# A change to a kernel

A Trainium2 kernel in raw Bass for eight cores. Each change is traced through the code before it is run; then its result is given, and at the end why.

## The inputs

From the reference program:

~~~python
kernel_name = 'mk_recurrent_d1_jaxref_1024_415e88'
~~~

The reference program's inputs, by name, type and shape, before any split over the cores:

~~~text
L0_attn_x: float32 [8, 4096, 1024]
L0_attn_W_qkv: float32 [1024, 3072]
L0_attn_b_qkv: float32 [3072]
L0_attn_ln_w: float32 [1024]
L0_attn_ln_b: float32 [1024]
L0_ffn_wqkv: float32 [2, 1024, 1536]
L0_ffn_q_scale: float32 [2, 64]
L0_ffn_k_scale: float32 [2, 64]
L0_ffn_wo: float32 [2, 512, 1024]
L0_ffn_ln_g: float32 [2, 1024]
L0_ffn_ln_b: float32 [2, 1024]
L0_ffn_w1: float32 [2, 1024, 5460]
L0_ffn_b1: float32 [2, 5460]
L0_ffn_w2: float32 [2, 2730, 1024]
L0_ffn_b2: float32 [2, 1024]
~~~

## The kernel

This version passes the check below. Parts that the changes do not touch are left out, as marked.

~~~python
import numpy as np
import ml_dtypes
import concourse.bass as bass
import concourse.mybir as mybir
from concourse.bass_utils import run_bass_kernel_spmd
from contextlib import ExitStack
F32 = mybir.dt.float32
BF16 = mybir.dt.bfloat16
AF = mybir.ActivationFunctionType
ALU = mybir.AluOpType
AX = mybir.AxisListType
NT = 4096
D = 1024
NKC = 8
WIN = 512
NW = NT // WIN
HEADS = 8
DH = 64
HID = 2730
PAIRS = 22
NTC = 8
NSTEP = 2 * NW
BF = ml_dtypes.bfloat16
def _host_consts():
# ... lines 25 to 27 left out
    half = np.arange(0, DH, 2, dtype=np.float64)
# ... lines 29 to 32 left out
    base = (half + 0.4 * DH) / (1.4 * DH)
    power = (t - NT // 2) / float(WIN // 2)
    scale = base[None, :] ** power[:, None]
    scale = np.concatenate([scale, scale], axis=-1)
# ... lines 37 to 41 left out
    jj = np.arange(128)[:, None]
# ... lines 43 to 45 left out
    past = np.where(jj >= r, 1.0, 0.0)
    fut = np.where(jj <= r, 1.0, 0.0)
    c["mask_pf"] = np.concatenate([past, fut], axis=1).astype(BF)
    c["eps_col"] = np.full((128, 1), 1.0e-5, np.float32)
    return c
# ... lines 51 to 57 stand in the diff
                                                         (128, D)))
    p["bqv_bc"] = rep(bq[2048:3072])
    p["lnw_bc"] = rep(inputs["L0_attn_ln_w"])
    p["lnb_bc"] = rep(inputs["L0_attn_ln_b"])
    wqkv = np.asarray(inputs["L0_ffn_wqkv"], np.float32)
    p["wqkv"] = np.ascontiguousarray(
# ... lines 64 to 125 left out
def fill_edges(n):
    per = [80 // (4 * nch(n))] * (4 * nch(n)) if 0 <= n < NSTEP else []
# ... lines 128 to 130 left out
        e.append(e[-1] + x)
    return e
# ... lines 133 to 143 stand in the diff
    dr = {}
# ... lines 145 to 151 stand in the diff
        ("qk_sc", [128, 2 * 4 * DH], F32), ("cols", [128, NCOLS], F32),
        ("ident_bf", [128, 128], BF16), ("ones_mean", [128, 128], BF16),
        ("tabs", [NW, 128, 4 * 4 * DH], F32),
        ("mask_band", [128, 384], F32), ("mask_pf", [128, 256], BF16),
        ("eps_col", [128, 1], F32),
    ]:
# ... lines 158 to 165 stand in the diff
        return nc.alloc_sbuf_tensor_at(name, shape, dtype, offset=base + off)
    def sem(name):
        return es.enter_context(nc.semaphore(name))
    yl = at("yl", [128, 4, NT], BF16, 0)
    yh = at("yh", [128, 4, NW, WIN + 1], BF16, 32768)
    o = 65600
    ident = at("ident", [128, 128], BF16, o)
    ones_m = at("ones_m", [128, 128], BF16, o + 256)
    mask_pf = at("c_mask_pf", [128, 256], BF16, o + 512)
    eps = at("c_eps", [128, 1], F32, o + 1024)
# ... lines 176 to 180 left out
    p2 = o + 3968
    R2 = p2
    W = [at(f"W{i}", [128, 8, 512], BF16, R2 + 8192 * i) for i in range(2)]
# ... lines 184 to 212 left out
    junk = at("p1junk", [128, D], BF16, o)
    xn_sb = [at(f"p1xn{i}", [128, D], BF16, o + 2048 + 2048 * i) for i in range(4)]
    x_sb = [at(f"p1x{i}", [128, D], F32, o + 10240 + 4096 * i) for i in range(8)]
    st = {nm: at(f"p1{nm}", [128, 32], F32, o + 43008 + 128 * i)
          for i, nm in enumerate(("s1", "s2", "nm", "m2", "var", "nb"))}
    ps2 = ExitStack()
# ... lines 219 to 260 stand in the diff
    d_c1 = [sem(f"d_c1{i}") for i in range(6)]
    d_c2 = [sem(f"d_c2{i}") for i in range(2)]
    d_wo = sem("d_wo")
    d_x = [sem(f"d_x{i}") for i in range(8)]
    p1_sq, p1_s1, p1_var, p1_ex, p1_nb, p1_xn, p1_tr, p1_ev = [
        sem(n) for n in ("p1_sq", "p1_s1", "p1_var", "p1_ex", "p1_nb", "p1_xn", "p1_tr", "p1_ev")]
    d_W = [sem(f"d_W{i}") for i in range(2)]
    d_tab = sem("d_tab")
    d_w1 = [sem(f"d_w1{i}") for i in range(4)]
    d_w2 = [sem(f"d_w2{i}") for i in range(2)]
    (pe_a, pe_t, pe_w1, pe_s, pe_pv, pe_wo, pe_st, pe_w2) = [sem(n) for n in (
        "pe_a", "pe_t", "pe_w1", "pe_s", "pe_pv", "pe_wo", "pe_st", "pe_w2")]
    (a_sq, a_cp, a_v, a_rs, a_ge, a_ex, a_dn, a_ysq, a_ln, a_h2) = [sem(n) for n in (
        "a_sq", "a_cp", "a_v", "a_rs", "a_ge", "a_ex", "a_dn", "a_ysq", "a_ln", "a_h2")]
    (v_ss, v_mx, v_ra, v_qn, v_tr, v_ff, v_mk, v_o, v_y, v_yc, v_ln, v_e, v_f, v_c0) = [
# ... lines 276 to 291 stand in the diff
    def flat(t):
        a = t[:]
        if len(a.shape) == 2:
            return a
        if len(a.shape) == 3:
# ... lines 297 to 306 left out
    def ntok(kc, t0, n):
        return ycur(kc, t0 // WIN, t0 % WIN, n)
# ... lines 309 to 317 left out
    def sp_W(sp, n, r):
# ... lines 319 to 327 left out
        sp.dma_start(out=flat(W[r % 2]), in_=dr["wqks"][n // NW, r]).then_inc(d_W[r % 2], 16)
    def sp_tab(sp, n):
        if n:
            sp.wait_ge(p_t2, n * 16)
        sp.dma_start(out=flat(tab), in_=dr["tabs"][n % NW]).then_inc(d_tab, 16)
    def sp_w1(sp, s, k):
# ... lines 334 to 338 left out
        sp.dma_start(out=flat(w1sl[K % 4]), in_=dr["w1s"][s // NW, k]).then_inc(d_w1[K % 4], 16)
    def sp_w2(sp, s, c):
        C = s * 8 + c
# ... lines 342 to 345 left out
        sp.dma_start(out=flat(w2sl[C % 2]), in_=dr["w2s"][s // NW, c]).then_inc(d_w2[C % 2], 16)
    def sp_prog(sp):
        for it in range(32):
            if it >= 8:
                sp.wait_ge(p1_xn, it - 7)
            sp.dma_start(out=x_sb[it % 8][:], in_=dr["x"][it * 128:(it + 1) * 128, :]
                         ).then_inc(d_x[it % 8], 16)
        sp_W(sp, 0, 0)
# ... lines 354 to 363 stand in the diff
                if s >= 0:
                    for k in range(4, 10):
                        sp_w1(sp, s, k)
# ... lines 367 to 372 stand in the diff
                for c in range(2):
                    sp_w2(sp, s, c)
            if n < NSTEP:
# ... lines 376 to 380 left out
            if n + 1 < NSTEP:
                sp_tab(sp, n + 1)
                sp_W(sp, n + 1, 0)
                sp_W(sp, n + 1, 1)
            if s >= 0:
# ... lines 386 to 425 stand in the diff
        pl.dma_start(out=flat(wo_sb), in_=dr["wo"][l]).then_inc(d_wo, 16)
    def pool_cast(pl, i):
        if i < 3:
            pl.dma_start(out=dr["wqks"][1, i], in_=dr["wqkv"][1, i]).then_inc(d_l1, 16)
        elif i < 9:
            a, b = (i - 3) * 4, min(PAIRS, (i - 2) * 4)
            pl.dma_start(out=dr["w1s"][1, a:b].rearrange("k p f -> (k p) f"),
                         in_=dr["w1"][1, a:b].rearrange("k p f -> (k p) f")).then_inc(d_l1, 16)
        elif i < 11:
            a = (i - 9) * 4
            pl.dma_start(out=dr["w2s"][1, a:a + 4].rearrange("k p f -> (k p) f"),
# ... lines 437 to 445 stand in the diff
        for r in range(3):
            pl.dma_start(out=dr["wqks"][0, r], in_=dr["wqkv"][0, r]).then_inc(d_cq, 16)
        pool_wo(pl, 0)
        for g in range(6):
            a, b = g * 4, min(PAIRS, g * 4 + 4)
            pl.dma_start(out=dr["w1s"][0, a:b].rearrange("k p f -> (k p) f"),
# ... lines 452 to 459 left out
        pl.memset(yh[:, :, 0, 0:1], 0.0).then_inc(ini, 1)
        pl.wait_ge(d_const, NCONST)
        for s in range(-1, NSTEP):
            n = s + 1
            if n >= NSTEP:
                break
# ... lines 466 to 474 stand in the diff
                pl.tensor_tensor(out=tab[:, i], in0=tab[:, i],
                                 in1=qk_sc[:, l, i, :].unsqueeze(1).to_broadcast([128, 4, DH]),
                                 op=ALU.mult).then_inc(p_tab, 1)
            pl.wait_ge(p_tab, 4 * n + 4)
            for i in range(8):
                I = n * 8 + i
                q4 = qc[i % 2][:].rearrange("p (h t c) -> p h t c", t=2, c=32)
# ... lines 482 to 487 left out
                pl.tensor_tensor(out=t1[:].rearrange("p (h d) -> p h d", d=DH),
                                 in0=qc[i % 2][:].rearrange("p (h d) -> p h d", d=DH),
                                 in1=ta.unsqueeze(1).to_broadcast([128, 8, DH]),
                                 op=ALU.mult).then_inc(p_t1, 1)
                for t in range(2):
                    pl.tensor_tensor(out=t4[:, :, t, :], in0=q4[:, :, 1 - t, :],
                                     in1=tb[:, 32 * t:32 * t + 32].unsqueeze(1)
                                     .to_broadcast([128, 8, 32]),
                                     op=ALU.mult).then_inc(p_t2, 1)
            for j, kc in enumerate(LN_POOL):
# ... lines 498 to 501 left out
                if j >= 2:
                    pl.wait_ge(a_h2, n * 8 + LN_ORDER.index(LN_POOL[j - 2]) + 1)
                pl.tensor_tensor(out=e[:], in0=hv(kc, n % NW, 0, 512), in1=rs[:],
                                 op=ALU.mult).then_inc(p_e, 1)
# ... lines 506 to 529 stand in the diff
        if k < 2:
            if s:
                pe.wait_ge(v_yc, s * 8 - 1 if k == 0 else s * 8)
        else:
            pe.wait_ge(v_ff, K - 1)
        for ga in range(2):
            if k == 0 and ga == 1 and s:
                pe.wait_ge(v_yc, s * 8)
            for j, kc in enumerate(LN_ORDER):
                if k == 0 and ga == 0:
                    pe.wait_ge(a_h2, s * 8 + j + 1)
                mm = pe.matmul(out=PS[:, 2 * (k % 2) + ga, :],
                               lhsT=w1sl[K % 4][:, kc, ga * 128:(ga + 1) * 128],
                               rhs=h2n[:, kc, :], start=(j == 0), stop=(j == 7))
            mm.then_inc(pe_w1, 1)
    def pe_unit(pe, n, u):
        r, tt = divmod(u, 4)
# ... lines 547 to 549 left out
        if u == 0:
            pe.wait_ge(a_h2, n * 8)
# ... lines 552 to 557 left out
        for kc in range(NKC):
            mm = pe.matmul(out=PS[:, 4 + u % 3, :], lhsT=hv(kc, w, tt * 128, 128),
                           rhs=W[r % 2][:, kc, :], start=(kc == 0), stop=(kc == NKC - 1))
        mm.then_inc(pe_a, 1)
    def pe_tr(pe, n, i):
        I = n * 8 + i
# ... lines 564 to 566 left out
        for p in range(4):
            mm = pe.matmul(out=PS[:, 7, p * 128:(p + 1) * 128],
# ... lines 569 to 604 left out
    def pe_fill(pe, s, a, b):
        for m in range(a, b):
            c, fk = divmod(m, PAIRS)
            C = s * 8 + c
# ... lines 609 to 633 left out
        for kc in range(NKC):
# ... lines 635 to 640 left out
    def pe_prog(pe):
        pe.wait_ge(d_const, NCONST)
        for it in range(32):
# ... lines 644 to 646 left out
            for kc in range(NKC):
                mm = pe.matmul(out=PS[:, 2 * (it % 4) + kc // 4, (kc % 4) * 128:(kc % 4) * 128 + 128],
                               lhsT=xn_sb[it % 4][:, kc * 128:(kc + 1) * 128], rhs=ident[:],
                               start=True, stop=True)
            mm.then_inc(p1_tr, 1)
# ... lines 652 to 654 left out
        for s in range(-1, NSTEP):
# ... lines 656 to 686 left out
                pe_fill(pe, s, e[J + 2], e[J + 3])
            pe_stats(pe, n)
# ... lines 689 to 755 stand in the diff
            I = n * 8 + u
            act.wait_ge(pe_a, n * 12 + u + 1)
# ... lines 758 to 761 left out
            act.activation(out=sqb[u % 2][:], in_=S, func=AF.Square).then_inc(a_sq, 1)
# ... lines 763 to 765 left out
        else:
            tt = u - 8
# ... lines 768 to 770 left out
            dst = vt[(n % 2) * 4 + tt][:].rearrange("p g (b d) -> p g b d", d=DH)
# ... lines 772 to 774 left out
    def act_rs(act, n, b):
        B = 2 * n + b
        act.wait_ge(v_mx, B + 1)
        act.activation(out=ss[:, b], in_=ss[:, b], func=AF.Ln).then_inc(a_rs, 1)
        act.wait_ge(a_rs, 2 * B + 1)
        act.activation(out=ss[:, b], in_=ss[:, b], func=AF.Exp, scale=-0.5).then_inc(a_rs, 1)
    def act_pair(act, s, k):
# ... lines 782 to 785 left out
        act.activation(out=gel[k % 2][:], in_=PS[:, 2 * (k % 2), :], func=AF.Gelu,
                       bias=b1_c(s // NW, 0, k)).then_inc(a_ge, 1)
    def act_chunk(act, n, j):
# ... lines 789 to 797 left out
        act.activation(out=pT[(p % 2) * 5 + ci][:, :, a:e], in_=PS[:, b:b + 2, a:e], func=AF.Exp,
                       bias=negm[:, n // NW:n // NW + 1], scale=8.0).then_inc(a_ex, 1)
# ... lines 800 to 812 left out
        for kc in range(NKC):
# ... lines 814 to 824 left out
        for j, kc in enumerate(LN_ORDER):
# ... lines 826 to 837 left out
    def act_prog(act):
        act.wait_ge(d_const, NCONST)
        act.wait_ge(ini, 12)
        act.mul(out=negm[:], in_=negm[:], mul=-8.0).then_inc(ini, 1)
        for g in range(9):
            if g < 8:
                for it in range(4 * g, 4 * g + 4):
# ... lines 845 to 847 left out
                    act.activation(out=junk[:], in_=x_sb[it % 8][:], func=AF.Square,
                                   accum_out=st["s2"][:, it:it + 1]).then_inc(p1_sq, 1)
            if g >= 1:
                act.wait_ge(p1_nb, g)
                for it in range(4 * g - 4, 4 * g):
                    if it >= 4:
                        act.wait_ge(p1_tr, it - 3)
                    act.activation(out=xn_sb[it % 4][:], in_=x_sb[it % 8][:], func=AF.Identity,
                                   scale=st["var"][:, it:it + 1], bias=st["nb"][:, it:it + 1]
                                   ).then_inc(p1_xn, 1)
            if g < 8:
                gs = slice(4 * g, 4 * g + 4)
                act.wait_ge(p1_var, 3 * g + 3)
                act.activation(out=st["var"][:, gs], in_=st["var"][:, gs], func=AF.Ln,
                               bias=eps[:]).then_inc(p1_ex, 1)
                act.wait_ge(p1_ex, 2 * g + 1)
                act.activation(out=st["var"][:, gs], in_=st["var"][:, gs], func=AF.Exp,
                               scale=-0.5).then_inc(p1_ex, 1)
        act.wait_ge(ini, 13)
        for s in range(-1, NSTEP):
# ... lines 868 to 879 left out
            for j in range(4 * N):
                p, ci = divmod(j, N)
                act_chunk(act, n, j)
                if p and ci == N - 1:
                    act_den(act, n, p - 1)
# ... lines 885 to 938 stand in the diff
            dve.wait_ge(pe_w1, 2 * K + 2)
            dve.wait_ge(a_ge, K + 1)
            if k == 0 and s:
                dve.wait_ge(pe_w2, s * 8)
            dve.scalar_tensor_tensor(out=ffn[:, k, :], in0=PS[:, 2 * (k % 2) + 1, :],
                                     scalar=b1_c(s // NW, 1, k), in1=gel[k % 2][:],
                                     op0=ALU.add, op1=ALU.mult).then_inc(v_ff, 1)
# ... lines 946 to 992 left out
        (m0, m1), (c0, c1) = chunks_of(n)[ci][2:4]
# ... lines 994 to 1006 left out
    def dve_yc(dve, s, c):
        l, w = divmod(s, NW)
        C = s * 8 + c
# ... lines 1010 to 1016 left out
        kc = LN_DVE[i]
# ... lines 1018 to 1025 left out
    def dve_prog(dve):
# ... lines 1027 to 1037 left out
        for g in range(9):
# ... lines 1039 to 1045 left out
                dve.tensor_scalar(out=st["nm"][:, gs], in0=st["s1"][:, gs], scalar1=-1.0 / D,
                                  scalar2=0.0, op0=ALU.mult, op1=ALU.add).then_inc(p1_var, 1)
                dve.wait_ge(p1_var, 3 * g + 1)
                dve.tensor_mul(out=st["m2"][:, gs], in0=st["nm"][:, gs], in1=st["nm"][:, gs]
                               ).then_inc(p1_var, 1)
                dve.wait_ge(p1_var, 3 * g + 2)
                dve.wait_ge(p1_sq, 4 * g + 4)
                dve.scalar_tensor_tensor(out=st["var"][:, gs], in0=st["s2"][:, gs],
                                         scalar=1.0 / D, in1=st["m2"][:, gs], op0=ALU.mult,
                                         op1=ALU.subtract).then_inc(p1_var, 1)
            if g >= 1:
                for it in range(4 * g - 4, 4 * g):
                    dve.wait_ge(p1_tr, it + 1)
                    w, t0 = it // 4, (it % 4) * 128
                    for hl in range(2):
                        src = PS[:, 2 * (it % 4) + hl, :].rearrange("p (g t) -> p g t", t=128)
                        dst = (yl[:, :, it * 128:it * 128 + 128] if hl == 0
                               else yh[:, :, w, 1 + t0:1 + t0 + 128])
                        ev = dve.tensor_copy(out=dst, in_=src)
# ... lines 1065 to 1074 left out
        c0 = 1
        for s in range(-1, NSTEP):
# ... lines 1077 to 1088 left out
            for j in range(4 * N):
# ... lines 1090 to 1093 left out
                if s >= 0:
                    for c in groups_done(n, j):
                        dve.wait_ge(v_c0, c0)
# ... lines 1097 to 1101 left out
                    dve_yc(dve, s, c)
            dve_o(dve, n, 3)
            if s >= 0:
# ... lines 1105 to 1111 stand in the diff
                dve.tensor_tensor(out=y, in0=y, in1=PS[:, 2 + c % 2, :], op=ALU.add
                                  ).then_inc(v_y, 1)
            if s >= 0:
# ... lines 1115 to 1130 left out
            if s >= 0 and s % NW < NW - 1:
                dve.wait_ge(p_e, n * 3 + 3)
                dve.wait_ge(pe_st, n * 8 + 8)
                dve.wait_ge(v_yc, s * 8 + 8)
                dve_col0(dve, s % NW)
# ... lines 1136 to 1196 stand in the diff
    block.vector(dve_prog)
    block.gpsimd(pool_prog)
# ... lines 1199 to 1206 left out
def kernel(**inputs):
# ... lines 1208 to 1210 left out
    base = {}
# ... lines 1212 to 1223 left out
~~~

## The check

Each version is built for the chip and then run in the instruction-level simulator with its race detector on. The run must end, and the outputs must be finite and agree with the reference within bounds. A version can fail by a data race, a semaphore race, a deadlock, NaN or inf, wrong values, a read of memory that it has not written, or a refusal by the build. The simulator fills memory that was never written with NaN and refuses most reads of bytes that still belong to an earlier tile.

## Change 1, to the kernel above

~~~diff
--- before.py
+++ after.py
@@ -51,7 +51,9 @@
 def _pack_params(inputs):
     p = {}
     p["x_full"] = np.ascontiguousarray(inputs["L0_attn_x"], dtype=np.float32)
-    p["W_qkv"] = np.ascontiguousarray(inputs["L0_attn_W_qkv"], dtype=np.float32)
+    Wq = np.asarray(inputs["L0_attn_W_qkv"], np.float32)
+    p["W_qkv"] = np.ascontiguousarray(
+        Wq.reshape(8, 128, 3, D).transpose(2, 1, 0, 3).reshape(3, 128, 8 * D))
     bq = np.asarray(inputs["L0_attn_b_qkv"], dtype=np.float32)
     p["bqkv_cols"] = np.ascontiguousarray(bq[0:2048].reshape(16, 128).T)
     rep = lambda a: np.ascontiguousarray(np.broadcast_to(np.asarray(a, np.float32).reshape(1, D),
@@ -133,11 +135,20 @@
 def groups_done(n, pos):
     e = fill_edges(n)
     return [c for c in range(8) if e[pos] < 22 * (c + 1) <= e[pos + 1]]
-def nbands(tc):
-    return max(0, tc * 4 - 2)
-def bands(tc):
-    jjs = [j for j in range(tc * 4 - 2, tc * 4 + 2) if 0 <= j < 32]
-    return jjs + ([30, 31] if tc == NTC - 1 else [])
+PV_AT = {}
+S_AT = {}
+for _tc in range(NTC):
+    _tiles = [j for j in range(_tc * 4 - 2, _tc * 4 + 2) if j >= 0] + ([30, 31] if _tc == 7 else [])
+    for _i, _j in enumerate(_tiles):
+        S_AT[_tc * 24 + 17 + _i if _i < 4 else 176 + 4 * _i + 4] = _j
+        PV_AT[(_tc + 1) * 24 + 1 + 4 * _i] = _j
+NG = 9 * 24 + 12
+def last_s(it):
+    g = [G for G, j in PV_AT.items() if j == it][0] + 1
+    return max([j + 1 for G, j in S_AT.items() if G < g])
+def t_before(jj):
+    g = [G for G, j in S_AT.items() if j == jj][0]
+    return max([j + 1 for G, j in PV_AT.items() if G + 1 <= g] + [0])
 def build_program():
     nc = bass.Bass("TRN2", target_bir_lowering=False)
     es = ExitStack()
@@ -145,7 +156,7 @@
     dr["x"] = nc.dram_tensor("x", [NT, D], F32, kind="ExternalInput").ap()
     dr["out"] = nc.dram_tensor("out", [NT, D], F32, kind="ExternalOutput").ap()
     for nm, shp, dt in [
-        ("W_qkv", [D, 3 * D], F32), ("bqkv_cols", [128, 16], F32),
+        ("W_qkv", [3, 128, 8 * D], F32), ("bqkv_cols", [128, 16], F32),
         ("bqv_bc", [128, D], F32), ("lnw_bc", [128, D], F32), ("lnb_bc", [128, D], F32),
         ("wqkv", [2, 3, 128, 4096], F32), ("wo", [2, 128, 4096], F32),
         ("w1", [2, PAIRS, 128, 2048], F32), ("w2", [2, 8, 128, PAIRS * 128], F32),
@@ -158,8 +169,8 @@
         dr[nm] = nc.dram_tensor(nm, shp, dt, kind="ExternalInput").ap()
     dr["w1s"] = nc.dram_tensor("w1s", [2, PAIRS, 128, 2048], BF16, kind="Internal").ap()
     dr["w2s"] = nc.dram_tensor("w2s", [2, 8, 128, PAIRS * 128], BF16, kind="Internal").ap()
-    dr["wqs"] = nc.dram_tensor("wqs", [D, 3 * D], BF16, kind="Internal").ap()
-    dr["xnTd"] = nc.dram_tensor("xnTd", [NKC, 128, NT], BF16, kind="Internal").ap()
+    dr["wqs"] = nc.dram_tensor("wqs", [3, 128, 8 * D], BF16, kind="Internal").ap()
+    dr["xnTd"] = nc.dram_tensor("xnTd", [NTC, 128, NKC, 512], BF16, kind="Internal").ap()
     dr["wqks"] = nc.dram_tensor("wqks", [2, 3, 128, 4096], BF16, kind="Internal").ap()
     base = -(-nc.sbuf_base // 32) * 32
     def at(name, shape, dtype, off):
@@ -219,42 +230,29 @@
     PS = ps2.enter_context(nc.psum_tensor("ps", [128, 8, 512], F32))
     ps2.close()
     ps3s = ExitStack()
-    ps3 = [ps3s.enter_context(nc.psum_tensor(f"ps3_{i}", [128, 512], F32)) for i in range(7)]
-    ps_tb3 = ps3s.enter_context(nc.psum_tensor("ps_tb3", [128, 1024], BF16))
+    for i in range(7):
+        ps3s.enter_context(nc.psum_tensor(f"ps_low{i}", [128, 512], F32))
+    T16 = ps3s.enter_context(nc.psum_tensor("ps_t16", [128, 1024], BF16))
     ps3s.close()
-    p3o = [p2]
-    def sb3(name, shape, dtype):
-        t = at(name, shape, dtype, p3o[0])
-        n = 4 if dtype == F32 else 2
-        for d in shape[1:]:
-            n *= d
-        p3o[0] += -(-n // 32) * 32
-        return t
-    lnw_bc = sb3("lnw_b", [128, 1024], F32)
-    lnb_bc = sb3("lnb_b", [128, 1024], F32)
-    bv_bc = sb3("bv_b", [128, 1024], F32)
-    mask_band = sb3("c_mask_band", [128, 384], F32)
-    bqkv_cols = sb3("c_bqkv_cols", [128, 16], F32)
-    x2_sb = [sb3(f"p3x2_{i}", [128, D], F32) for i in range(4)]
-    junk3 = sb3("p3junk", [128, D], BF16)
-    xnT2 = [[sb3(f"p3xnT{par}_{kc}", [128, 512], BF16) for kc in range(NKC)]
-            for par in range(2)]
-    qT3 = [sb3(f"p3qT{kc}", [128, 768], BF16) for kc in range(NKC)]
-    kT3 = [sb3(f"p3kT{kc}", [128, 768], BF16) for kc in range(NKC)]
-    v3 = [sb3(f"p3v{s}", [128, 1024], BF16) for s in range(8)]
-    wslab = [sb3(f"p3ws{i}", [128, 512], BF16) for i in range(8)]
-    vslab = [sb3(f"p3vs{i}", [128, 1024], BF16) for i in range(3)]
-    sT3 = [sb3(f"p3sT{i}", [128, 384], BF16) for i in range(4)]
-    s_nat = [sb3(f"p3sn{i}", [128, 1024], BF16) for i in range(2)]
-    t_half = sb3("p3th", [128, 512], BF16)
-    tmp3 = sb3("p3tmp", [128, 512], BF16)
-    g_sb = sb3("p3g", [128, 1024], BF16)
-    sg_sb = sb3("p3sg", [128, 1024], BF16)
-    out_sb = [sb3(f"p3out{i}", [128, D], F32) for i in range(2)]
-    osq = [sb3(f"osq{i}", [128, 1], F32) for i in range(2)]
-    orow = {nm: sb3(f"p3o{nm}", [128, 1], F32)
-            for nm in ("s1", "s1b", "mean", "m2", "var")}
-    assert base + p3o[0] <= nc.sbuf_usable_end
+    W3 = at("W3", [128, 3, NKC, D], BF16, R2)
+    xnT = [at(f"xnT{i}", [128, NKC, 512], BF16, R2 + 49152 + 8192 * i) for i in range(2)]
+    qT3 = at("qT3", [128, NKC, 768], BF16, R2 + 65536)
+    assert R2 + 77824 == o
+    kT3 = at("kT3", [128, NKC, 768], BF16, o)
+    v3 = [at(f"v3_{i}", [128, D], BF16, o + 12288 + 2048 * i) for i in range(8)]
+    sT3 = [at(f"sT3_{i}", [128, 384], BF16, o + 28672 + 768 * i if i < 5 else 65600 + 256)
+           for i in range(6)]
+    lnw_bc = at("lnw_b", [128, D], F32, o + 32512)
+    lnb_bc = at("lnb_b", [128, D], F32, o + 36608)
+    bv_bc = at("bv_b", [128, D], F32, o + 40704)
+    x2 = [at(f"x2_{i}", [128, D], F32, o + 44800 + 4096 * i) for i in range(3)]
+    sn = [at(f"sn{i}", [128, D], BF16, o + 57088 + 2048 * i) for i in range(2)]
+    g_sb = [at(f"g_sb{i}", [128, D], BF16, o + 61184 + 2048 * i) for i in range(2)]
+    ost = {nm: [at(f"o{nm}{i}", [128, 1], F32, 65600 + 1120 + 64 * i2 + 32 * i) for i in range(2)]
+           for i2, nm in enumerate(("s1", "s2", "mean", "m2", "var"))}
+    assert base + o + 65280 <= nc.sbuf_usable_end
+    mask_band = at("c_mask_band", [128, 384], F32, 65600 + 1664)
+    bqkv_cols = at("c_bqkv_cols", [128, 16], F32, 65600 + 3712)
     d_const, ini, d_spill, d_l1, d_wqs = [
         sem(n) for n in ("d_const", "ini", "d_spill", "d_l1", "d_wqs")]
     d_cq = sem("d_cq")
@@ -276,16 +274,15 @@
         sem(n) for n in ("v_ss", "v_mx", "v_ra", "v_qn", "v_tr", "v_ff", "v_mk", "v_o", "v_y",
                          "v_yc", "v_ln", "v_e", "v_f", "v_c0")]
     (p_tab, p_t1, p_t2, p_e, p_f) = [sem(n) for n in ("p_tab", "p_t1", "p_t2", "p_e", "p_f")]
-    d_row3 = sem("d_row3")
+    d_row3, d_mb = sem("d_row3"), sem("d_mb")
+    d_W3 = [sem(f"d_W3{i}") for i in range(3)]
     d_xn3 = [sem(f"d_xn3{i}") for i in range(2)]
-    d_x2 = [sem(f"d_x2{i}") for i in range(4)]
-    d_ws = [sem(f"d_ws{i}") for i in range(8)]
-    d_v3 = [sem(f"d_v3{i}") for i in range(3)]
-    d_out = [sem(f"d_out{i}") for i in range(2)]
-    (pe_q3, a_q3, pe_v3, v_v3, pe_bs, v_sT, pe_o3, a_os, ln_o, v_th, p_m3, p_a3,
-     pe_tb, a_si, v_sg, v_out) = [sem(n) for n in (
-         "pe_q3", "a_q3", "pe_v3", "v_v3", "pe_bs", "v_sT", "pe_o3", "a_os", "ln_o",
-         "v_th", "p_m3", "p_a3", "pe_tb", "a_si", "v_sg", "v_out")]
+    d_x2 = [sem(f"d_x2{i}") for i in range(3)]
+    d_out = [sem(f"d_out{i}") for i in range(3)]
+    (pe_q3, a_q3, v_v3, pe_bs, v_sT, pe_o3, v_s1, a_s2, v_st, a_st, v_sn, p_m3, p_a3,
+     pe_tb, a_si, v_out) = [sem(n) for n in (
+         "pe_q3", "a_q3", "v_v3", "pe_bs", "v_sT", "pe_o3", "v_s1", "a_s2", "v_st", "a_st",
+         "v_sn", "p_m3", "p_a3", "pe_tb", "a_si", "v_out")]
     CONSTS = [(ident, "ident_bf"), (ones_m, "ones_mean"), (mask_pf, "mask_pf"),
               (eps, "eps_col"), (cols, "cols"), (qk_sc, "qk_sc")]
     NCONST = 16 * len(CONSTS)
@@ -354,10 +351,11 @@
         sp_W(sp, 0, 1)
         sp_tab(sp, 0)
         sp.wait_ge(p1_ev, 32)
-        for kc in range(4):
-            sp.dma_start(out=dr["xnTd"][kc], in_=yl[:, kc, :]).then_inc(d_spill, 16)
-            sp.dma_start(out=dr["xnTd"][4 + kc].rearrange("p (w t) -> p w t", w=NW),
-                         in_=yh[:, kc, :, 1:WIN + 1]).then_inc(d_spill, 16)
+        for w in range(NW):
+            sp.dma_start(out=dr["xnTd"][w, :, 0:4, :], in_=yl[:, :, w * WIN:(w + 1) * WIN]
+                         ).then_inc(d_spill, 16)
+            sp.dma_start(out=dr["xnTd"][w, :, 4:8, :], in_=yh[:, :, w, 1:WIN + 1]
+                         ).then_inc(d_spill, 16)
         for s in range(-1, NSTEP):
             n = s + 1
             if n < NSTEP:
@@ -367,6 +365,19 @@
                 sp_W(sp, n, 2)
                 if n == NW:
                     sp.wait_ge(d_l1, 16 * 11)
+            else:
+                sp.wait_ge(a_h2, NSTEP * 8)
+                sp.wait_ge(d_spill, 256)
+                sp.wait_ge(d_wqs, 48)
+                sp.dma_start(out=W3[:, 0].rearrange("p k f -> p (k f)"), in_=dr["wqs"][0]
+                             ).then_inc(d_W3[0], 16)
+                for i in range(2):
+                    sp.dma_start(out=xnT[i][:], in_=dr["xnTd"][i]).then_inc(d_xn3[i], 16)
+                sp.dma_start(out=mask_band[:], in_=dr["mask_band"]).then_inc(d_mb, 16)
+                sp.dma_start(out=bqkv_cols[:], in_=dr["bqkv_cols"]).then_inc(d_mb, 16)
+                for r in range(1, 3):
+                    sp.dma_start(out=W3[:, r].rearrange("p k f -> p (k f)"), in_=dr["wqs"][r]
+                                 ).then_inc(d_W3[r], 16)
             if s >= 0:
                 for k in range(10 if n < NSTEP else 4, PAIRS):
                     sp_w1(sp, s, k)
@@ -386,40 +397,29 @@
                 for c in range(6, 8):
                     sp_w2(sp, s, c)
         sp.wait_ge(v_yc, 128)
-        sp.wait_ge(d_wqs, 128)
-        sp.wait_ge(d_row3, 80)
-        for kc in range(1, NKC, 2):
-            sp.dma_start(out=xnT2[0][kc][:], in_=dr["xnTd"][kc, :, 0:512]
-                         ).then_inc(d_xn3[0], 16)
-        for tc in range(NTC):
-            for g in range(4):
-                for kc in range(NKC):
-                    n = tc * 32 + g * 8 + kc
-                    if n >= 8:
-                        sp.wait_ge(pe_q3, n - 7)
-                    sp.dma_start(out=wslab[kc][:],
-                                 in_=dr["wqs"][kc * 128:(kc + 1) * 128, g * 512:(g + 1) * 512]
-                                 ).then_inc(d_ws[kc], 16)
-            for n in range(tc * 16, tc * 16 + 16):
-                if n >= 3:
-                    sp.wait_ge(pe_v3, n - 2)
-                kc = n % 8
-                sp.dma_start(out=vslab[n % 3][:],
-                             in_=dr["wqs"][kc * 128:(kc + 1) * 128, 2048:3072]
-                             ).then_inc(d_v3[n % 3], 16)
-            if tc + 1 < NTC:
-                if tc >= 1:
-                    sp.wait_ge(pe_v3, tc * 16)
-                for kc in range(1, NKC, 2):
-                    sp.dma_start(out=xnT2[(tc + 1) % 2][kc][:],
-                                 in_=dr["xnTd"][kc, :, (tc + 1) * 512:(tc + 2) * 512]
-                                 ).then_inc(d_xn3[(tc + 1) % 2], 16)
-            for it in bands(tc):
-                sp.wait_ge(v_out, it + 1)
-                sp.dma_start(out=dr["out"][it * 128:(it + 1) * 128, :], in_=out_sb[it % 2][:]
-                             ).then_inc(d_out[it % 2], 16)
-        sp.wait_ge(d_out[0], 16 * 16)
-        sp.wait_ge(d_out[1], 16 * 16)
+        for t, nm in [(bv_bc, "bqv_bc"), (lnw_bc, "lnw_bc"), (lnb_bc, "lnb_bc")]:
+            sp.dma_start(out=t[:], in_=dr[nm]).then_inc(d_row3, 16)
+        for it in range(3):
+            sp.dma_start(out=x2[it][:], in_=dr["x"][it * 128:(it + 1) * 128, :]
+                         ).then_inc(d_x2[it], 16)
+        for G in range(NG):
+            tc, g = divmod(G, 24)
+            if g == 4 and 1 <= tc < NTC - 1:
+                sp.wait_ge(pe_q3, tc * 24)
+                sp.dma_start(out=xnT[(tc + 1) % 2][:], in_=dr["xnTd"][tc + 1]
+                             ).then_inc(d_xn3[(tc + 1) % 2], 16)
+            it = PV_AT.get(G - 9)
+            if it is not None:
+                sp.wait_ge(v_out, 2 * it + 2)
+                sp.dma_start(out=dr["out"][it * 128:(it + 1) * 128, :], in_=x2[it % 3][:]
+                             ).then_inc(d_out[it % 3], 16)
+            it = PV_AT.get(G - 12)
+            if it is not None and it + 3 < 32:
+                sp.wait_ge(d_out[it % 3], 16 * (it // 3 + 1))
+                sp.dma_start(out=x2[it % 3][:], in_=dr["x"][(it + 3) * 128:(it + 4) * 128, :]
+                             ).then_inc(d_x2[it % 3], 16)
+        for i in range(3):
+            sp.wait_ge(d_out[i], 16 * len(range(i, 32, 3)))
     def pool_wo(pl, l):
         if l:
             pl.wait_ge(pe_wo, 64)
@@ -437,9 +437,7 @@
                          in_=dr["w2"][1, a:a + 4].rearrange("k p f -> (k p) f")
                          ).then_inc(d_l1, 16)
         else:
-            kc = i - 11
-            pl.dma_start(out=dr["wqs"][kc * 128:(kc + 1) * 128, :],
-                         in_=dr["W_qkv"][kc * 128:(kc + 1) * 128, :]).then_inc(d_wqs, 16)
+            pl.dma_start(out=dr["wqs"][i - 11], in_=dr["W_qkv"][i - 11]).then_inc(d_wqs, 16)
     def pool_prog(pl):
         for t, nm in CONSTS:
             pl.dma_start(out=flat(t), in_=dr[nm]).then_inc(d_const, 16)
@@ -466,9 +464,9 @@
             l = n // NW
             if n == NW:
                 pool_wo(pl, 1)
-            if 1 <= n <= 10:
+            if 1 <= n <= 7:
                 pool_cast(pl, 2 * n - 2)
-                if 2 * n - 1 < 19:
+                if 2 * n - 1 < 14:
                     pool_cast(pl, 2 * n - 1)
             pl.wait_ge(d_tab, 16 * (n + 1))
             for i in range(4):
@@ -506,24 +504,14 @@
                 pl.wait_ge(p_e, J + 1)
                 pl.tensor_tensor(out=e[:], in0=e[:], in1=nb[:], op=ALU.subtract
                                  ).then_inc(p_f, 1)
-        pl.wait_ge(v_yc, 128)
-        for t, nm in [(lnw_bc, "lnw_bc"), (lnb_bc, "lnb_bc"), (bv_bc, "bqv_bc"),
-                      (mask_band, "mask_band"), (bqkv_cols, "bqkv_cols")]:
-            pl.dma_start(out=t[:], in_=dr[nm]).then_inc(d_row3, 16)
-        pl.wait_ge(d_row3, 80)
+        pl.wait_ge(d_row3, 48)
         for it in range(32):
-            for half in range(2):
-                n = it * 2 + half
-                hs = slice(half * 512, (half + 1) * 512)
-                pl.wait_ge(v_th, n + 1)
-                if n:
-                    pl.wait_ge(p_a3, n)
-                pl.tensor_mul(out=tmp3[:], in0=t_half[:], in1=lnw_bc[:, hs]).then_inc(p_m3, 1)
-                pl.wait_ge(p_m3, n + 1)
-                if it >= 2:
-                    pl.wait_ge(v_sg, it - 1)
-                pl.tensor_add(out=s_nat[it % 2][:, hs], in0=tmp3[:], in1=lnb_bc[:, hs]
-                              ).then_inc(p_a3, 1)
+            pl.wait_ge(v_sn, it + 1)
+            pl.tensor_tensor(out=sn[it % 2][:], in0=sn[it % 2][:], in1=lnw_bc[:], op=ALU.mult
+                             ).then_inc(p_m3, 1)
+            pl.wait_ge(p_m3, it + 1)
+            pl.tensor_tensor(out=sn[it % 2][:], in0=sn[it % 2][:], in1=lnb_bc[:], op=ALU.add
+                             ).then_inc(p_a3, 1)
     def pe_pair(pe, s, k):
         K = s * PAIRS + k
         pe.wait_ge(d_w1[K % 4], 16 * (K // 4 + 1))
@@ -689,67 +677,77 @@
             if s >= 0:
                 pe_fill(pe, s, e[J + 3], e[J + 4])
         pe.wait_ge(v_yc, 128)
-        pe.wait_ge(d_row3, 80)
-        for tc in range(NTC):
-            xnT = xnT2[tc % 2]
-            pe.wait_ge(d_xn3[tc % 2], 128 * (tc // 2 + 1))
-            for g in range(4):
-                if g == 0 and tc:
-                    pe.wait_ge(v_v3, tc * 8)
-                if g:
-                    pe.wait_ge(a_q3, (tc * 4 + g) * 16)
+        for G in range(NG):
+            tc, g = divmod(G, 24)
+            if tc < NTC:
+                pe_proj(pe, tc, g)
+            if G in PV_AT:
+                pe_pv3(pe, PV_AT[G])
+            if G - 1 in PV_AT:
+                pe_t3(pe, PV_AT[G - 1])
+            if G in S_AT:
+                pe_s3(pe, S_AT[G])
+    def pe_proj(pe, tc, g):
+        r, m = divmod(g, 8)
+        n = tc * 24 + g
+        if m == 0 and tc == 0:
+            pe.wait_ge(d_W3[r], 16)
+        if g == 0:
+            pe.wait_ge(d_xn3[tc % 2], 16 * (tc // 2 + 1))
+        if n >= 3:
+            tcp, gp = divmod(n - 3, 24)
+            if gp < 16:
+                pe.wait_ge(a_q3, tcp * 16 + gp + 1)
+            else:
+                pe.wait_ge(v_v3, tcp * 8 + gp - 15)
+        for kc in range(NKC):
+            if r < 2:
+                mm = pe.matmul(out=PS[:, n % 3, :], lhsT=W3[:, r, kc, m * 128:(m + 1) * 128],
+                               rhs=xnT[tc % 2][:, kc, :], start=(kc == 0), stop=(kc == NKC - 1))
+            else:
+                mm = pe.matmul(out=PS[:, n % 3, :],
+                               lhsT=xnT[tc % 2][:, kc, (m // 2) * 128:(m // 2) * 128 + 128],
+                               rhs=W3[:, 2, kc, (m % 2) * 512:(m % 2) * 512 + 512],
+                               start=(kc == 0), stop=(kc == NKC - 1))
+        mm.then_inc(pe_q3, 1)
+    def pe_s3(pe, jj):
+        nb3 = min(3, 32 - jj)
+        b0 = jj % 6
+        first = min(nb3, 6 - b0)
+        pe.wait_ge(a_q3, 16 * (min(jj + 2, 31) // 4 + 1))
+        if jj:
+            pe.wait_ge(v_sT, jj)
+        if t_before(jj):
+            pe.wait_ge(a_si, t_before(jj))
+        for c0, c1, q0 in ((0, first, b0), (first, nb3, 0)):
+            if c0 < c1:
                 for kc in range(NKC):
-                    pe.wait_ge(d_ws[kc], 16 * (tc * 4 + g + 1))
-                    for mi in range(4):
-                        mm = pe.matmul(out=ps3[mi][:], lhsT=wslab[kc][:, mi * 128:(mi + 1) * 128],
-                                       rhs=xnT[kc][:], start=(kc == 0), stop=(kc == NKC - 1))
-                    mm.then_inc(pe_q3, 1)
-            for wv in range(2):
-                if wv == 0:
-                    pe.wait_ge(a_q3, (tc * 4 + 4) * 16)
-                else:
-                    pe.wait_ge(v_v3, tc * 8 + 4)
-                for kc in range(NKC):
-                    n = tc * 16 + wv * 8 + kc
-                    pe.wait_ge(d_v3[n % 3], 16 * (n // 3 + 1))
-                    for tt in (wv * 2, wv * 2 + 1):
-                        for half in range(2):
-                            mm = pe.matmul(out=ps3[(tt % 2) * 2 + half][:],
-                                           lhsT=xnT[kc][:, tt * 128:(tt + 1) * 128],
-                                           rhs=vslab[n % 3][:, half * 512:(half + 1) * 512],
-                                           start=(kc == 0), stop=(kc == NKC - 1))
-                    mm.then_inc(pe_v3, 1)
-            for jj in bands(tc):
-                W = min(384, NT - jj * 128)
-                if jj:
-                    pe.wait_ge(v_sT, jj)
-                for bi in range((W + 127) // 128):
-                    ib = jj + bi
-                    for kc in range(NKC):
-                        mm = pe.matmul(out=ps3[4][:, bi * 128:bi * 128 + 128],
-                                       lhsT=kT3[kc][:, (jj % 6) * 128:(jj % 6) * 128 + 128],
-                                       rhs=qT3[kc][:, (ib % 6) * 128:(ib % 6) * 128 + 128],
-                                       start=(kc == 0), stop=(kc == NKC - 1))
-                mm.then_inc(pe_bs, 1)
-                if jj:
-                    pe.wait_ge(v_th, jj * 2)
-                pe.wait_ge(v_sT, jj + 1)
-                pe.wait_ge(v_v3, tc * 8 + 8)
-                jts = [j for j in range(jj - 2, jj + 1) if j >= 0]
-                for half in range(2):
-                    for i, j2 in enumerate(jts):
-                        off = (jj - j2) * 128
-                        mm = pe.matmul(out=ps3[5 + half][:], lhsT=sT3[j2 % 4][:, off:off + 128],
-                                       rhs=v3[j2 % 8][:, half * 512:(half + 1) * 512],
-                                       start=(i == 0), stop=(i == len(jts) - 1))
-                mm.then_inc(pe_o3, 1)
-                if jj:
-                    pe.wait_ge(a_si, jj)
-                for kc in range(NKC):
-                    tr = pe.transpose(out=ps_tb3[:, kc * 128:(kc + 1) * 128],
-                                      in_=ntok(kc, jj * 128, 128),
-                                      identity=ident[:])
-                tr.then_inc(pe_tb, 1)
+                    mm = pe.matmul(out=PS[:, 7, c0 * 128:c1 * 128],
+                                   lhsT=kT3[:, kc, b0 * 128:b0 * 128 + 128],
+                                   rhs=qT3[:, kc, q0 * 128:(q0 + c1 - c0) * 128],
+                                   start=(kc == 0), stop=(kc == NKC - 1))
+        mm.then_inc(pe_bs, 1)
+    def pe_pv3(pe, it):
+        jts = [j for j in range(it - 2, it + 1) if j >= 0]
+        pe.wait_ge(v_sT, it + 1)
+        pe.wait_ge(v_v3, 2 * it + 2)
+        if it >= 2:
+            pe.wait_ge(v_sn, it - 1)
+        for half in range(2):
+            for i, j in enumerate(jts):
+                mm = pe.matmul(out=PS[:, 3 + 2 * (it % 2) + half, :],
+                               lhsT=sT3[j % 6][:, (it - j) * 128:(it - j) * 128 + 128],
+                               rhs=v3[j % 8][:, half * 512:(half + 1) * 512],
+                               start=(i == 0), stop=(i == len(jts) - 1))
+        mm.then_inc(pe_o3, 1)
+    def pe_t3(pe, it):
+        if it:
+            pe.wait_ge(a_si, it)
+        pe.wait_ge(v_sT, last_s(it))
+        for kc in range(NKC):
+            tr = pe.transpose(out=T16[:, kc * 128:(kc + 1) * 128], in_=ntok(kc, it * 128, 128),
+                              identity=ident[:])
+        tr.then_inc(pe_tb, 1)
     def act_unit(act, n, u):
         S = PS[:, 4 + u % 3, :]
         if u < 8:
@@ -885,54 +883,47 @@
             act_den(act, n, 3)
             act_ln(act, n)
         act.wait_ge(v_yc, 128)
-        act.wait_ge(d_row3, 80)
-        for kc in range(0, NKC, 2):
-            act.dma_start(out=xnT2[0][kc][:], in_=dr["xnTd"][kc, :, 0:512]).then_inc(d_xn3[0], 16)
-        for tc in range(NTC):
-            for g in range(4):
-                act.wait_ge(pe_q3, tc * 32 + g * 8 + 8)
-                if nbands(tc) and g == 0:
-                    act.wait_ge(pe_bs, nbands(tc))
-                for mi in range(4):
-                    m = g * 4 + mi
-                    dst = qT3[m] if m < 8 else kT3[m - 8]
-                    for q4 in range(4):
-                        cb = (tc * 4 + q4) % 6
-                        act.activation(out=dst[:, cb * 128:(cb + 1) * 128],
-                                       in_=ps3[mi][:, q4 * 128:(q4 + 1) * 128],
-                                       func=AF.Identity, bias=bqkv_cols[:, m:m + 1]
-                                       ).then_inc(a_q3, 1)
-            if tc + 1 < NTC:
-                act.wait_ge(pe_v3, max(1, tc) * 16)
-                for kc in range(0, NKC, 2):
-                    act.dma_start(out=xnT2[(tc + 1) % 2][kc][:],
-                                  in_=dr["xnTd"][kc, :, (tc + 1) * 512:(tc + 2) * 512]
-                                  ).then_inc(d_xn3[(tc + 1) % 2], 16)
-            for it in bands(tc):
-                if it >= 4:
-                    act.wait_ge(v_out, it - 3)
-                act.dma_start(out=x2_sb[it % 4][:], in_=dr["x"][it * 128:(it + 1) * 128, :]
-                              ).then_inc(d_x2[it % 4], 16)
-                act.wait_ge(pe_o3, it + 1)
-                if it:
-                    act.wait_ge(ln_o, 9 * (it - 1) + 4)
-                for half in range(2):
-                    if it * 2 + half:
-                        act.wait_ge(a_os, it * 2 + half)
-                    act.activation(out=junk3[:, 0:512], in_=ps3[5 + half][:], func=AF.Square,
-                                   accum_out=osq[half][:]).then_inc(a_os, 1)
-                act.wait_ge(ln_o, 9 * it + 4)
-                act.mul(out=orow["mean"][:], in_=orow["s1"][:], mul=1.0 / D).then_inc(ln_o, 1)
-                act.wait_ge(ln_o, 9 * it + 5)
-                act.activation(out=orow["m2"][:], in_=orow["mean"][:], func=AF.Square
-                               ).then_inc(ln_o, 1)
-                act.wait_ge(ln_o, 9 * it + 7)
-                act.activation(out=orow["var"][:], in_=orow["var"][:], func=AF.Sqrt,
-                               bias=eps[:]).then_inc(ln_o, 1)
+        act.wait_ge(d_mb, 32)
+        for G in range(NG):
+            tc, g = divmod(G, 24)
+            if tc < NTC and g < 16:
+                act_q3(act, tc, g)
+            if G - 2 in PV_AT:
+                it = PV_AT[G - 2]
+                act.wait_ge(v_s1, it + 1)
+                if it >= 2:
+                    act.wait_ge(v_out, 2 * it - 2)
+                act.activation(out=sn[it % 2][:].rearrange("p (h f) -> p h f", h=2),
+                               in_=PS[:, 3 + 2 * (it % 2):5 + 2 * (it % 2), :], func=AF.Square,
+                               accum_out=ost["s2"][it % 2][:]).then_inc(a_s2, 1)
+            if G - 3 in PV_AT:
+                it = PV_AT[G - 3]
                 act.wait_ge(pe_tb, it + 1)
-                if it:
-                    act.wait_ge(v_sg, it)
-                act.activation(out=g_sb[:], in_=ps_tb3[:], func=AF.Silu).then_inc(a_si, 1)
+                if it >= 2:
+                    act.wait_ge(v_out, 2 * it - 3)
+                act.activation(out=g_sb[it % 2][:], in_=T16[:], func=AF.Silu).then_inc(a_si, 1)
+            if G - 4 in PV_AT:
+                it = PV_AT[G - 4]
+                var = ost["var"][it % 2]
+                act.wait_ge(v_st, 3 * it + 3)
+                act.activation(out=var[:], in_=var[:], func=AF.Ln, bias=eps[:]).then_inc(a_st, 1)
+                act.wait_ge(a_st, 2 * it + 1)
+                act.activation(out=var[:], in_=var[:], func=AF.Exp, scale=-0.5).then_inc(a_st, 1)
+    def act_q3(act, tc, g):
+        n = tc * 24 + g
+        r, m = divmod(g, 8)
+        b0 = (tc * 4) % 6
+        dst = qT3 if r == 0 else kT3
+        act.wait_ge(pe_q3, n + 1)
+        if g == 0 and tc:
+            act.wait_ge(pe_bs, tc * 4 - 2)
+        first = min(4, 6 - b0)
+        for c0, c1, q0 in ((0, first, b0), (first, 4, 0)):
+            if c0 < c1:
+                ev = act.activation(out=dst[:, m, q0 * 128:(q0 + c1 - c0) * 128],
+                                    in_=PS[:, n % 3, c0 * 128:c1 * 128], func=AF.Identity,
+                                    bias=bqkv_cols[:, g:g + 1])
+        ev.then_inc(a_q3, 1)
     def dve_slot(dve, s, n, k):
         if s >= 0:
             K = s * PAIRS + k
@@ -1105,7 +1096,7 @@
                 for c in groups_done(n, J + 1):
                     dve_yc(dve, s, c)
             if n == 0:
-                dve.wait_ge(d_spill, 128)
+                dve.wait_ge(d_spill, 256)
             for c in range(NKC):
                 y = ycur(c, n % NW, 0, 512)
                 dve.wait_ge(pe_wo, n * 8 + c + 1)
@@ -1136,61 +1127,69 @@
                 c0 += 1
                 dve.wait_ge(v_c0, c0)
         dve.wait_ge(v_yc, 128)
-        dve.wait_ge(d_row3, 80)
-        for tc in range(NTC):
-            for wv in range(2):
-                dve.wait_ge(pe_v3, tc * 16 + wv * 8 + 8)
-                if nbands(tc):
-                    dve.wait_ge(pe_o3, nbands(tc))
-                for tt in (wv * 2, wv * 2 + 1):
-                    for half in range(2):
-                        hs = slice(half * 512, (half + 1) * 512)
-                        dve.tensor_add(out=v3[(tc * 4 + tt) % 8][:, hs],
-                                       in0=ps3[(tt % 2) * 2 + half][:], in1=bv_bc[:, hs]
-                                       ).then_inc(v_v3, 1)
-            for it in bands(tc):
-                W = min(384, NT - it * 128)
-                dve.wait_ge(pe_bs, it + 1)
+        dve.wait_ge(d_mb, 32)
+        dve.wait_ge(d_row3, 48)
+        for G in range(NG):
+            tc, g = divmod(G, 24)
+            if tc < NTC and g >= 16:
+                m = g - 16
+                n = tc * 24 + g
+                tile = tc * 4 + m // 2
+                dve.wait_ge(pe_q3, n + 1)
+                if tile >= 8:
+                    dve.wait_ge(pe_o3, tile - 5)
+                hs = slice((m % 2) * 512, (m % 2) * 512 + 512)
+                dve.tensor_tensor(out=v3[tile % 8][:, hs], in0=PS[:, n % 3, :], in1=bv_bc[:, hs],
+                                  op=ALU.add).then_inc(v_v3, 1)
+            if G in S_AT:
+                jj = S_AT[G]
+                wd = min(384, NT - jj * 128)
+                dve.wait_ge(pe_bs, jj + 1)
+                if jj >= 6:
+                    dve.wait_ge(pe_o3, jj - 3)
+                dve.tensor_tensor(out=sT3[jj % 6][:, 0:wd], in0=PS[:, 7, 0:wd],
+                                  in1=mask_band[:, 0:wd], op=ALU.mult).then_inc(v_sT, 1)
+            if G - 1 in PV_AT:
+                it = PV_AT[G - 1]
+                i = it % 2
+                dve.wait_ge(pe_o3, it + 1)
                 if it >= 2:
-                    dve.wait_ge(pe_o3, it - 1)
-                dve.tensor_mul(out=sT3[it % 4][:, 0:W], in0=ps3[4][:, 0:W],
-                               in1=mask_band[:, 0:W]).then_inc(v_sT, 1)
-                base = 9 * it
-                dve.wait_ge(a_os, 2 * it + 2)
-                if it:
-                    dve.wait_ge(ln_o, base)
-                dve.reduce_sum(out=orow["s1"][:], in_=ps3[5][:], axis=AX.X).then_inc(ln_o, 1)
-                dve.reduce_sum(out=orow["s1b"][:], in_=ps3[6][:], axis=AX.X).then_inc(ln_o, 1)
-                dve.wait_ge(ln_o, base + 2)
-                dve.tensor_add(out=orow["s1"][:], in0=orow["s1"][:], in1=orow["s1b"][:]
-                               ).then_inc(ln_o, 1)
-                dve.wait_ge(ln_o, base + 3)
-                dve.tensor_add(out=orow["s1b"][:], in0=osq[0][:], in1=osq[1][:]).then_inc(ln_o, 1)
-                dve.wait_ge(ln_o, base + 6)
-                dve.scalar_tensor_tensor(out=orow["var"][:], in0=orow["s1b"][:], scalar=1.0 / D,
-                                         in1=orow["m2"][:], op0=ALU.mult, op1=ALU.subtract
-                                         ).then_inc(ln_o, 1)
-                dve.wait_ge(ln_o, base + 8)
-                dve.reciprocal(out=orow["var"][:], in_=orow["var"][:]).then_inc(ln_o, 1)
-                dve.wait_ge(ln_o, base + 9)
-                for half in range(2):
-                    n = it * 2 + half
-                    if n:
-                        dve.wait_ge(p_m3, n)
-                    dve.tensor_scalar(out=t_half[:], in0=ps3[5 + half][:],
-                                      scalar1=orow["mean"][:], scalar2=orow["var"][:],
-                                      op0=ALU.subtract, op1=ALU.mult).then_inc(v_th, 1)
-                dve.wait_ge(p_a3, 2 * it + 2)
+                    dve.wait_ge(v_sn, it - 1)
+                dve.reduce_sum(out=ost["s1"][i][:], in_=PS[:, 3 + 2 * i:5 + 2 * i, :], axis=AX.XY
+                               ).then_inc(v_s1, 1)
+                dve.wait_ge(v_s1, it + 1)
+                dve.tensor_scalar(out=ost["mean"][i][:], in0=ost["s1"][i][:], scalar1=1.0 / D,
+                                  scalar2=0.0, op0=ALU.mult, op1=ALU.add).then_inc(v_st, 1)
+                dve.wait_ge(v_st, 3 * it + 1)
+                dve.tensor_mul(out=ost["m2"][i][:], in0=ost["mean"][i][:], in1=ost["mean"][i][:]
+                               ).then_inc(v_st, 1)
+            if G - 3 in PV_AT:
+                it = PV_AT[G - 3]
+                i = it % 2
+                dve.wait_ge(a_s2, it + 1)
+                dve.wait_ge(v_st, 3 * it + 2)
+                dve.scalar_tensor_tensor(out=ost["var"][i][:], in0=ost["s2"][i][:],
+                                         scalar=1.0 / D, in1=ost["m2"][i][:], op0=ALU.mult,
+                                         op1=ALU.subtract).then_inc(v_st, 1)
+            if G - 5 in PV_AT:
+                it = PV_AT[G - 5]
+                i = it % 2
+                dve.wait_ge(a_st, 2 * it + 2)
+                dve.tensor_scalar(out=sn[i][:].rearrange("p (h f) -> p h f", h=2),
+                                  in0=PS[:, 3 + 2 * i:5 + 2 * i, :],
+                                  scalar1=ost["mean"][i][:], scalar2=ost["var"][i][:],
+                                  op0=ALU.subtract, op1=ALU.mult).then_inc(v_sn, 1)
+            if G - 9 in PV_AT:
+                it = PV_AT[G - 9]
+                i = it % 2
+                dve.wait_ge(p_a3, it + 1)
                 dve.wait_ge(a_si, it + 1)
-                if it:
-                    dve.wait_ge(v_out, it)
-                dve.tensor_mul(out=sg_sb[:], in0=s_nat[it % 2][:], in1=g_sb[:]).then_inc(v_sg, 1)
-                dve.wait_ge(v_sg, it + 1)
-                dve.wait_ge(d_x2[it % 4], 16 * (it // 4 + 1))
-                if it >= 2:
-                    dve.wait_ge(d_out[it % 2], 16 * (it // 2))
-                dve.tensor_add(out=out_sb[it % 2][:], in0=x2_sb[it % 4][:], in1=sg_sb[:]
-                               ).then_inc(v_out, 1)
+                dve.tensor_tensor(out=sn[i][:], in0=sn[i][:], in1=g_sb[i][:], op=ALU.mult
+                                  ).then_inc(v_out, 1)
+                dve.wait_ge(v_out, 2 * it + 1)
+                dve.wait_ge(d_x2[it % 3], 16 * (it // 3 + 1))
+                dve.tensor_tensor(out=x2[it % 3][:], in0=x2[it % 3][:], in1=sn[i][:], op=ALU.add
+                                  ).then_inc(v_out, 1)
     block = es.enter_context(nc.Block())
     block.tensor(pe_prog)
     block.scalar(act_prog)
~~~

### Trace

1. Hunks in order.
 - Packing: `W_qkv` becomes [3,128,8·1024].
 - Schedule: `PV_AT`, `S_AT`, `last_s`, `t_before` replace `bands`; NG = 228.
 - DRAM: `wqs` [3,128,8192], `xnTd` [8,128,8,512].
 - Memory: `W3`, `xnT`, `qT3` from R2; `kT3` to `g_sb` from `o`; `sT3_5`, `ost`, `mask_band`, `bqkv_cols` in the 65600 area; `T16` in PSUM bank 7.
 - Semaphores: new set for the last phase.
 - SP: spill in 16 DMAs, early loads at n == NSTEP, new tail.
 - Pool: 14 casts, whole-row LN affine.
 - PE, ACT, DVE: last phase rebuilt over G.

2. Packing. Row kc·128+p, column r·1024+f goes to [r][p][kc·1024+f]. `W3[:, r, kc, m*128:...]` reads that element. The cast is `dr["wqs"][i - 11]`, i = 11..13, on gpsimd, where a casting DMA is allowed.

3. Casts and spill. n = 1..7 calls i = 0..13, all 14. Indices 0..10 give `d_l1` 176 = 16·11, issued by n = 6, before the n == 8 wait. `d_wqs` reaches 48. The spill issues 16 DMAs, so 256, and DVE waits 256 before changing y. Both shapes are [128,4,512].

4. Schedule values. S tiles 0,1 at G 17,18; 2..5 at 41..44; 26..29 at 185..188; 30 at 196; 31 at 200. PV 0,1 at 25,29; 2..5 at 49,53,57,61; 26..31 at 193,197,...,213. The last `G - 9` is 222, the last `G - 12` is 225, both below 228.

5. Space. R2 = 65600+3968 = 69568; W3 49152 + xnT 16384 + qT3 12288 = 77824, so o = 147392. From o: kT3 12288, v3 to 28672, five sT3 to 32512, three rows to 44800, x2 to 57088, sn to 61184, g to 65280. End = 212672 plus base. Usable is about 212,800, a margin below 200 bytes. The old layout ended near 195296, so it proves nothing here, and base is not printed. The Python assert decides; this stays a residual risk.

6. Does `sT3_5` overwrite a live constant? It covers 256..1024 of the 65600 area: `ones_m` and `mask_pf`, which the new phase does not read. `ident` (0..256) and `eps` (1024) survive. `ost` sits at 1120..1412 and is written after `v_yc` 128.

7. Early loads. SP waits `a_h2` 128, so all LN of step 15 is finished, while FFN of s = 15 still runs. W3 and xnT cover R2..R2+65536, and `mask_band` 1664..3200 of the constants. Could FFN buffers or `cols` lie there? The allocations on lines 176-180 and 184-212 are left out, so the printed lines cannot show an overlap. A 2048-byte `qk_sc` would fit exactly between 1664 and 3712, and its Pool reads end before `a_h2` 128. No deadlock arises from the wait: PE's first pair of s = 15 needs the same `a_h2` 128, and the h2 work belongs to the previous iteration.

8. Projection banks. Bank n%3; PE waits for the consumer of n-3. At n = 3 it needs `a_q3` 1; at n = 19 (gp = 16) it needs `v_v3` 1; at n = 24 (previous gp = 21) `v_v3` 6. All match the ACT and DVE increments. xnT for chunk tc+1 waits `pe_q3` tc·24, the end of chunk tc-1, whose slot it takes; chunk 2 then makes `d_xn3[0]` 32.

9. q/k ring of six tiles. Chunk tc overwrites tiles 4tc-6..4tc-3; ACT waits `pe_bs` 4tc-2, so S of tile 4tc-3 is finished. S(jj) reads k jj and q jj..jj+2: jj = 1 needs `a_q3` 16, jj = 2 needs 32, jj = 29 needs 128. Wrapping is split by `first`, for example jj = 4: q slots 4,5, then 0.

10. Do scores and transposes collide in bank 7? `pe_s3` waits `v_sT` jj and `a_si` t_before. `pe_t3` waits `a_si` it and `v_sT` last_s. For it = 0, last_s = 2; for it = 27 (t3 at 198), S tile 30 at 196 counts, giving 31; for S 30, t_before = 27, since t3(26) is at 194. At equal G the code issues t3 first, and `G + 1 <= g` agrees. Each write therefore follows both readers, and the readers follow their own producer.

11. PV banks 3-4 and 5-6. DVE `reduce_sum` waits `pe_o3`; ACT Square waits `v_s1` it+1, so the two readers are in turn; DVE normalises after `a_st`, later than Square. PE it waits `v_sn` it-1, the final read of it-2. The Trainium skill's PSUM page makes even two simultaneous readers a collision; this chain closes that.

12. Slot reuse. sT3: jj waits `pe_o3` jj-3, the last use of jj-6 (tile 30 needs 27, PV 26 at G 193). v3: tile t waits t-5, the last use of t-8. sn: Square waits `v_out` 2it-2, both DVE ops of it-2. g_sb: 2it-3 is the product of it-2. ost: the reduce waits `v_sn` it-1 before rewriting it-2's slots. x2: output waits 2it+2, reload waits `d_out`, the add waits `d_x2`.

13. Cycles? DVE at PV+1 needs PE at PV; ACT at PV+2 needs DVE at PV+1, including `v_out` of it-2, which is issued at PV(it-2)+9 = PV+1. ACT at PV+4 needs DVE PV+3; DVE PV+5 needs ACT PV+4. PE S(30) at 196 needs ACT at 196, which needs t3 at 194 and DVE at 186. The x2 reload at PV+12 precedes the next use at PV+21. Every wait looks to an earlier place.

14. Same-engine hazards. mean waits `v_s1`; m2 waits `v_st` 3it+1; var waits 3it+2; the in-place Ln and Exp wait `v_st` and `a_st`; the x2 add waits `v_out` 2it+1; the Pool add waits `p_m3`. Each of these semaphores is raised by one engine in one order. DMA counts mixed on `d_mb` (32) and `d_row3` (48) are awaited only in full.

15. Values. var = s2/1024 − mean², then exp(−0.5·ln(var+eps)); bf16 rounding matches the former bf16 temporaries. Pool touches SBUF only. `T16` holds bf16 transposes in an even unit-step run.

16. No printed line gives a race, a cycle or a wrong value. The riskiest access is bank 7 shared by scores and transposes, closed by `pe.wait_ge(v_sT, last_s(it))` and `pe.wait_ge(a_si, t_before(jj))`. The remaining risk is the unseen layout under the early W3 loads and the tight space. The forecast is a pass.

Verdict before the run: it passes the check (chance of passing: 77 in 100).

### Result

The version passed the check. It also gave the right result on a Trainium2 chip.

## Why change 1 passed

A near version failed with a data race:

~~~text
RaceCondition: Single-core race (core 0)
READ(sn0_155) without proper synchronization with prior op WRITE(sn0_155) which is Activation instruction #1702, but this READ is only synchronized with Activation instructions through #1699.
Prior Instruction I-23364 : ACT Activation out=[dt.bfloat16@sn0_155_set:[[1024, 128], [1, 1024]], dt.float32@os20_161_set:[[1, 128], [1, 1]]] in=[dt.float32@ps_set+1536:[[4096, 128], [1, 1024]], 0, 1, 0] func=ActivationFunctionType.Square  update:S[a_s2]++1
[cut]
~~~

From that version to this one:

~~~diff
--- before.py
+++ after.py
@@ -141,5 +141,5 @@
     _tiles = [j for j in range(_tc * 4 - 2, _tc * 4 + 2) if j >= 0] + ([30, 31] if _tc == 7 else [])
     for _i, _j in enumerate(_tiles):
-        S_AT[_tc * 24 + 17 + _i] = _j
+        S_AT[_tc * 24 + 17 + _i if _i < 4 else 176 + 4 * _i + 4] = _j
         PV_AT[(_tc + 1) * 24 + 1 + 4 * _i] = _j
 NG = 9 * 24 + 12
@@ -893,5 +893,5 @@
                 act.wait_ge(v_s1, it + 1)
                 if it >= 2:
-                    act.wait_ge(v_out, 2 * it - 3)
+                    act.wait_ge(v_out, 2 * it - 2)
                 act.activation(out=sn[it % 2][:].rearrange("p (h f) -> p h f", h=2),
                                in_=PS[:, 3 + 2 * (it % 2):5 + 2 * (it % 2), :], func=AF.Square,
~~~

The point that the near version missed is the two-slot buffer `sn`. ACT's Square for tile it uses `sn[it % 2]` as scratch, while DVE's last read of tile it-2 there is the final add into `x2`. DVE raises `v_out` twice per tile: for tile it-2 the product brings it to 2·it−3 and the add to 2·it−2. The line `act.wait_ge(v_out, 2 * it - 2)` therefore covers both.

The near version waited for `2 * it - 3`, so only the product was covered. The message names a WRITE of `sn0` by the Square that updates `a_s2` and reads the PSUM at `+1536`, which is bank 3, an even tile. The reader is cut from the message, but the code leaves only DVE's add of tile it-2: its other reads of that slot end no later than the product, which the wait covers, and the reads of tile it follow Square through `a_st`.

Square's other wait, `v_s1`, helps only sometimes. PV of tiles 0, 2 and 4 stand at G 25, 49 and 57. The add of tile 0 falls at G 34, before the reduce of tile 2 at G 50, so `v_s1` covers it. The add of tile 2 falls at G 58, where DVE's code places the reduce of tile 4 first. Tile 4, in `sn0`, is the first exposed case.

The other differing line moves only the scores of tiles 30 and 31 and does not touch `sn`. By the code it closes a second fault that the run did not reach: with them at G 189 and 190, PE at 190 would wait for `v_sT` 31, DVE's tile 30 for `pe_o3` 27, and PE raises that only at G 193.

The deciding rule comes from the code's counts and from the Trainium skill's overview: engines run in parallel and synchronize only through semaphores.

The trace in hindsight. The forecast was right. Step 12 decided it: "Square waits `v_out` 2it-2, both DVE ops of it-2", which is exactly the count that the near version missed by one.

Step 13 is false in three generalities. "PV(it-2)+9 = PV+1" fails across chunks: for tile 6 it is 57+9 = 66 against 73+1 = 74. "the next use at PV+21" fails for tile 0, whose slot is next used at 53+9 = 62, which is PV+37. Both true distances leave more room. "Every wait looks to an earlier place" fails too: by the step's own words PE's S(30) at 196 waits for ACT at the same 196, and DVE's mask multiply waits for the scores of its own G. These same-place waits close no cycle, so its conclusion stands.

Steps 5 and 7 left the space total and the early loads open, because base and the older layout are not printed; the pass settles both for this build.

To carry over. When one engine reuses a rotating buffer as scratch, count the increments another engine makes per tile and check that the wait covers its last read of that slot, not the operation before it. Check it where the schedule places the two tiles closest together.
